# A change to a kernel

A Trainium2 kernel in raw Bass for eight cores. Each change is traced through the code before it is run; then its result is given, and at the end why.

## The inputs

From the reference program:

~~~python
kernel_name = 'mk_xattn_ffn_d2_seqx_r4_8a31a8'
~~~

The reference program's inputs, by name, type and shape, before any split over the cores:

~~~text
x: float32 [16, 256, 256]
ctx_768: float32 [16, 256, 192]
mask_BxS_bk0: bool [16, 256]
L0_xattn_q_w: float32 [256, 256]
L0_xattn_q_b: float32 [256]
L0_xattn_kv_w: float32 [192, 512]
L0_xattn_kv_b: float32 [512]
L0_xattn_proj_w: float32 [256, 256]
L0_xattn_proj_b: float32 [256]
L0_ffn_w_gate: float32 [704, 256]
L0_ffn_w_up: float32 [704, 256]
L0_ffn_w_down: float32 [256, 704]
L1_xattn_Wq: float32 [256, 256]
L1_xattn_Wkv: float32 [512, 192]
L1_ffn_ternary_weight: int32 [256, 256]
L1_ffn_bias: float32 [256]
L1_ffn_act_scale: float32 []
~~~

## The kernel

This version passes the check below. Parts that the changes do not touch are left out, as marked.

~~~python
from contextlib import ExitStack
import concourse.bass as bass
from concourse import mybir
F32 = mybir.dt.float32
F16 = mybir.dt.float16
I32 = mybir.dt.int32
U8 = mybir.dt.uint8
ALU = mybir.AluOpType
ACT = mybir.ActivationFunctionType
AX_X = mybir.AxisListType.X
CORES = 8
P = 128
BATCH, N, C = 16, 256, 256
B = BATCH // CORES
CC = 192
H, D = 16, 16
I = 704
BLK = 16
T = N // P
KC = C // P
CK = CC // 2
IC = 6
# ... lines 23 to 30 stand in the diff
EPS = 1e-5
# ... lines 32 to 40 stand in the diff
    rep = lambda a: a.unsqueeze(2).to_broadcast([P, n, BLK])
    need(step(vec.tensor_reduce(amax, wide(src), AX_X, ALU.max, apply_absolute_value=True)))
    need(step(vec.tensor_scalar(scale, amax, 1.0 / 6.0, 1e-12, ALU.mult, ALU.max)))
    s_inv = step(vec.reciprocal(inv, scale))
    s_scaled = step(vec.tensor_scalar(scaled, scale, gain, None, ALU.mult))
    need(s_inv)
    s_xn = step(vec.tensor_tensor(wide(f0), wide(src), rep(inv), ALU.mult))
    need(s_scaled)
    s_t1 = step(vec.scalar_tensor_tensor(t1, scaled, 2.0 ** 15 + 1, scaled, ALU.mult, ALU.subtract))
# ... lines 50 to 54 left out
    s_t = step(vec.tensor_scalar(f1, f1, 1.5 * 2.0 ** 22, 1.5 * 2.0 ** 22, ALU.mult, ALU.max))
    need(s_sh)
    step(vec.tensor_tensor(sl16, scaled, sh, ALU.subtract))
    s_sh16 = step(vec.tensor_copy(sh16, sh))
    need(s_t)
    s_sum = step(vec.scalar_tensor_tensor(f0, f0, 1.0 - 2.0 ** -22, f1, ALU.mult, ALU.add))
    need(s_sum)
    s_grid = step(vec.tensor_tensor(r16, f0, f1, ALU.subtract))
    need(s_grid)
# ... lines 64 to 71 stand in the diff
        sems = {}
        def sem(name):
            if name not in sems:
                sems[name] = ctx.enter_context(nc.semaphore(name))
            return sems[name]
        def sb(name, shape, dt=F32):
            return ctx.enter_context(nc.sbuf_tensor(name, shape, dt))
        def per_batch(name, shape, dt=F32):
            return [sb(f"{name}{b}", shape, dt) for b in batches]
        banks = ctx.enter_context(nc.psum_tensor("banks", [P, 8, 512], F32))
        bank = lambda n: banks[:, n, :]
# ... lines 83 to 87 left out
        w_kv0 = sb("w_kv0", [P, 2, 2 * C])
# ... lines 89 to 96 left out
        qb = sb("qb", [P, 2])
# ... lines 98 to 113 left out
        ctxT = per_batch("ctxT", [CK + 1, 2, N])
        m_in = per_batch("m_in", [P, T], U8)
        m_f = per_batch("m_f", [P, T])
        y = per_batch("y", [P, T, C])
        stats = {s: per_batch(f"stats_{s}", [P, T, 6]) for s in "PFQL"}
        mean_var = {s: per_batch(f"mean_var_{s}", [P, T, 2]) for s in "PFQL"}
        var_eps = {s: per_batch(f"var_eps_{s}", [P, T]) for s in "PFQL"}
        rstd = {s: per_batch(f"rstd_{s}", [P, T]) for s in "PFQL"}
# ... lines 122 to 134 stand in the diff
        x3b = per_batch("x3b", [P, T, C])
        f_grid = sb("f_grid", [P, T * C], F16)
        f_lo = per_batch("f_scale_lo", [P, 96], F16)
        f_q = per_batch("f_q", [P, 2, T, C], F16)
        f_qT = per_batch("f_qT", [P, 2, KC, N], F16)
# ... lines 140 to 144 left out
        l_x = [f_q[b][:, 0, :, :] for b in batches]
        l_xT = [f_qT[b][:, 0, :, :] for b in batches]
        fills = []
# ... lines 148 to 154 stand in the diff
                pe.wait_ge(sem(f"bank_read{at(name) % SHARED}"), at(name) // SHARED)
        def filled(ins, name):
            ins.then_inc(sem(f"bank_filled{at(name) % SHARED}"), 1)
        def wait_filled(eng, name):
            eng.wait_ge(sem(f"bank_filled{at(name) % SHARED}"), at(name) // SHARED + 1)
        def read(ins, name):
            ins.then_inc(sem(f"bank_read{at(name) % SHARED}"), 1)
        def wait_read(eng, name):
            eng.wait_ge(sem(f"bank_read{at(name) % SHARED}"), at(name) // SHARED + 1)
        rounds = [(l, b) for l in (0, 1) for b in batches]
        round_of = lambda l, b: rounds.index((l, b))
        halves_of = lambda name, rows=P: bank_of(name)[0:rows, :].rearrange("p (c n) -> p c n", c=2)
        block = ctx.enter_context(nc.Block())
        @block.tensor
        def _(pe):
            def transpose32(name, src):
                take_bank(pe, name)
                for c in range(KC):
                    for t in range(T):
                        last = nc.tensor.transpose(bank_of(name)[:, c * N + t * P:c * N + (t + 1) * P],
                                                   src[:, t, c * P:(c + 1) * P], ident[:, :])
                filled(last, name)
            def transpose16(name, srcs, rows=P):
                take_bank(pe, name)
                t16 = bank_of(name).bitcast(F16)
                for n, s in enumerate(srcs):
                    last = nc.tensor.transpose(t16[0:rows, n * P:(n + 1) * P], s, ident16[:, :])
                filled(last, name)
            def features(name, w, xT, rows):
                take_bank(pe, name)
                for m in range(2):
                    for c in range(2):
                        last = nc.tensor.matmul(bank_of(name)[:, m * N:(m + 1) * N],
# ... lines 188 to 190 left out
            def tokens(name, xT, w, rows, col):
                take_bank(pe, name)
                for t in range(T):
                    for c in range(2):
                        last = nc.tensor.matmul(bank_of(name)[:, t * C:(t + 1) * C],
                                                xT[0:rows[c], c, t * P:(t + 1) * P], w[0:rows[c], c, col:col + C],
                                                start=(c == 0), stop=(c == 1))
                filled(last, name)
            def product(dst, a, b, chunks):
                terms = [(p_a, p_b, c) for c in chunks for p_a, p_b in ((0, 0), (1, 0), (0, 1))]
                for n, (p_a, p_b, c) in enumerate(terms):
                    last = nc.tensor.matmul(dst, a(p_a, c), b(p_b, c), start=(n == 0), stop=(n == len(terms) - 1))
                return last
            def weight_t(n, p, k):
                pe.wait_ge(sem(("w_hi_ready", "w_lo_ready")[p]), n + 1)
                at_ = lambda c: (c * KC + k) * P if n < 2 else (k * IC + c) * P
                transpose16(f"W{n}{p}{k}", [w_parts[n % 2][:, p, at_(c):at_(c) + P] for c in range(IC)])
            def weight(n):
# ... lines 209 to 262 stand in the diff
                for t in range(T):
                    name = f"O{l}{b}{t}"
                    take_bank(pe, name)
                    for g in range(4):
                        last = nc.tensor.transpose(bank_of(name)[:, g * P:(g + 1) * P],
                                                   oT[:, g, t * P:(t + 1) * P], ident[:, :])
                    filled(last, name)
# ... lines 270 to 295 left out
            def down(t, b):
                name = f"DN{t}{b}"
                for p in range(2):
                    wait_read(pe, f"H{t}{p}{b}")
# ... lines 300 to 313 left out
            def linear(b):
# ... lines 315 to 317 left out
                take_bank(pe, name)
                for t in range(T):
                    for c in range(KC):
                        last = nc.tensor.matmul(bank_of(name)[:, t * C:(t + 1) * C],
# ... lines 322 to 333 stand in the diff
            for b in batches:
                pe.wait_ge(sem(f"loaded_ctx{b}"), 16)
                features(f"k0{b}", w_kv0, ctxT[b], (CK + 1, CK))
                pe.wait_ge(sem("loaded_q0"), 16)
                pe.wait_ge(sem(f"P_y{b}"), T)
# ... lines 339 to 372 stand in the diff
            gate_or_up("U", 0, 0, 0)
            o_rows(0, 1)
            weight_t(2, 1, 0)
            gate_or_up("G", 0, 1, 0)
            weight_t(2, 1, 1)
            gate_or_up("U", 0, 1, 0)
            project(1)
            tokens("v11", ctxT[1], w_kv1, (CK, CK), C)
# ... lines 381 to 391 left out
            query1_features(0)
            down(0, 1)
# ... lines 394 to 422 stand in the diff
        @block.sync
# ... lines 424 to 447 stand in the diff
                             ).then_inc(sem("out_stored"), 16)
            whole = I // P * P
            for b in batches:
                load(f"ctx{b}", ctxT[b][0:CK, :, :], ctx_t[b].rearrange("(c k) n -> k c n", k=CK))
                if b == 0:
                    load("kv0", w_kv0[0:CK, :, :], kv_w.rearrange("(c p) n -> p c n", p=CK))
                    load("kv0", w_kv0[CK:CK + 1, 0, :], kv_b.unsqueeze(0))
                load(f"x{b}", xr[b][:, :, :], x[b].rearrange("(t p) c -> p t c", p=P))
            load("q0", w_q0[:, :, :], q_w.rearrange("(c p) n -> p c n", p=P))
            with nc.allow_non_contiguous_dma(reason="256 biases, once"):
                load("qb", qb[:, :], q_b.rearrange("(c p) -> p c", p=P))
            sp.wait_ge(sem("pad_zeroed"), 2)
            load("gate", nat["gate"][:, 0:IC - 1, :], w_gate[0:whole, :].rearrange("(c p) n -> p c n", p=P))
# ... lines 461 to 486 stand in the diff
        @block.scalar
        def _(act):
            def load(name, dst, src):
                act.dma_start(dst, src).then_inc(sem(f"loaded_{name}"), 16)
            def copy(name, dst, src):
                wait_filled(act, name)
                read(nc.scalar.activation(dst, src, ACT.Copy), name)
            def parts_hi(w, l, b):
                name = f"{w}{l}{b}"
# ... lines 496 to 510 stand in the diff
                wait_filled(act, name)
                nc.scalar.activation(v_aug[l][b][:, :, :, 0:D],
                                     bank_of(name).rearrange("p (t h d) -> p t h d", t=T, h=H), ACT.Copy
                                     ).then_inc(sem(f"v_ready{l}{b}"), 1)
                act.wait_ge(sem(f"v_ready{l}{b}"), 1)
                act.sem_inc(sem(f"bank_read{at(name) % SHARED}"), 1)
            def weight_part(n, p, k):
                name = f"W{n}{p}{k}"
                t16 = bank_of(name).bitcast(F16)
                if n < 2:
                    copy(name, w_gu[:, p, k, n * I:(n + 1) * I], t16[:, 0:I])
                else:
                    copy(name, w_dn[:, p, :, k * P:(k + 1) * P],
                         t16[:, 0:IP].rearrange("p (c m) -> p c m", c=IC))
            def weight(n):
# ... lines 526 to 540 stand in the diff
                    wait_filled(act, "O{}{}{}".format(*rounds[r - 1], T - 1))
                act.wait_ge(sem("pv_done"), 4 * r + 2 * half + 2)
                nc.scalar.activation(oT[:, 2 * half:2 * half + 2, :],
                                     bank(O_BANK).rearrange("p (g n) -> p g n", g=2), ACT.Copy
                                     ).then_inc(sem("o_bank_read"), 1)
            def copy_max(l, b, f):
                copy(f"M{l}{b}{f}", m_T[l][b][:, f, :], bank_of(f"M{l}{b}{f}").bitcast(F16)[0:H, 0:N])
# ... lines 548 to 562 left out
            def quantized(b):
                copy(f"FT{b}", f_qT[b][:, :, :, :].rearrange("p a c n -> p (a c n)"), bank_of(f"FT{b}").bitcast(F16))
            def bring_table(func):
                nc.scalar.activation(rstd["P"][0][:, :], rstd["P"][1][:, :], func)
            def integers(b):
                copy(f"XI{b}", l_xT[b][:, :, :].rearrange("p c n -> p (c n)"),
                     bank_of(f"XI{b}").bitcast(F16)[:, 0:KC * N])
            for b in batches:
# ... lines 571 to 578 stand in the diff
            load("q1", w_q1[:, :, :], wq1_t.rearrange("(c p) n -> p c n", p=P))
            load("t", nat_t[:, :, :], wt_t.rearrange("(c p) n -> p c n", p=P))
            load("b1", b1[:, :], bias1.partition_broadcast(P))
            load("asc", asc[:, :], act_scale.partition_broadcast(P))
            with nc.allow_non_contiguous_dma(reason="256 bytes a sequence"):
                for b in batches:
# ... lines 585 to 612 stand in the diff
                weight_part(2, c, 1)
            transposed("OX1", 1)
            values_in(1, 1)
# ... lines 616 to 629 left out
            hidden(1, 1)
# ... lines 631 to 654 stand in the diff
            def inverse_deviation(s, b):
                pool.wait_ge(sem(f"{s}_ve{b}"), 1)
                nc.gpsimd.tensor_tensor(rstd[s][b][:, :], var_eps[s][b][:, :], minus_half[:, :], ALU.pow
                                        ).then_inc(sem(f"{s}_rstd{b}"), 1)
            def lo_product(lo, grid, scale, n):
                wide = lambda a: a.rearrange("p (b k) -> p b k", k=BLK)
                return nc.gpsimd.tensor_tensor(wide(lo), wide(grid),
                                               scale[:, 0:n].unsqueeze(2).to_broadcast([P, n, BLK]), ALU.mult)
            def weight(n, name, meanwhile=lambda: None):
                b3 = lambda a: a.rearrange("p (b k) -> p b k", k=BLK)
                src = nat[name][:, :, :].rearrange("p c n -> p (c n)")
                pool.wait_ge(sem("w_inv_ready"), n + 1)
                nc.gpsimd.tensor_tensor(b3(wf0[:, :]), b3(src), w_inv[n][:, :].unsqueeze(2).to_broadcast(
                    [P, IC * C // BLK, BLK]), ALU.mult).then_inc(sem("w_xn_ready"), 1)
                if n == 0:
                    pool.wait_ge(sem("w_xn_ready"), 1)
                    nc.gpsimd.memset(nat["down"][:, :, I:IP], 0.0).then_inc(sem("down_padded"), 1)
                meanwhile()
                pool.wait_ge(sem("w_step_ready"), n + 1)
                nc.gpsimd.tensor_tensor(wf0[:, :], wf0[:, :], wf1[:, :], ALU.add).then_inc(sem("w_rounded"), 1)
                pool.wait_ge(sem("w_rounded"), n + 1)
                nc.gpsimd.tensor_tensor(w_grid[n % 2][:, :], wf0[:, :], wf1[:, :], ALU.subtract
                                        ).then_inc(sem("w_grid_ready"), 1)
# ... lines 678 to 692 left out
            def biased(b):
                pool.wait_ge(sem("loaded_pb"), 16)
                pool.wait_ge(sem(f"P_y{b}"), T)
                for t in range(T):
                    ins = nc.gpsimd.tensor_tensor(xr[b][:, t, :], xr[b][:, t, :], pb[:, :], ALU.add)
                ins.then_inc(sem(f"xb_ready{b}"), 1)
            def add_bias(b):
                pool.wait_ge(sem("loaded_b1"), 16)
                pool.wait_ge(sem(f"x3_ready{b}"), T)
                for t in range(T):
                    ins = nc.gpsimd.tensor_tensor(x3b[b][:, t, :], xr[b][:, t, :], b1[:, :], ALU.add)
                ins.then_inc(sem(f"x3b_ready{b}"), 1)
# ... lines 705 to 711 left out
                                        ).then_inc(sem("ident_ready"), 1)
# ... lines 713 to 722 stand in the diff
            pool.wait_ge(sem("v_aug_zeroed"), 2 * B)
            for l in (0, 1):
                for b in batches:
                    nc.gpsimd.memset(v_aug[l][b][:, :, :, D:D + 1], 1.0).then_inc(sem("v_aug_ones"), 1)
            weight(0, "gate")
            weight_products(0)
            weight(1, "up", lambda: [biased(b) for b in batches])
# ... lines 730 to 748 left out
        def _(dve):
            chain = [0]
            def step(ins):
                chain[0] += 1
                ins.then_inc(sem("dve_chain"), 1)
                return chain[0]
            def need(n):
                dve.wait_ge(sem("dve_chain"), n)
            def normalize(s, src, b, factor=None, meanwhile=lambda: None):
# ... lines 758 to 760 left out
                for t in range(T):
                    need(aggr[t])
                    last = step(nc.vector.bn_aggr(mean_var[s][b][:, t, :], stats[s][b][:, t, :]))
# ... lines 764 to 769 left out
                if factor is not None:
                    last = step(nc.vector.tensor_tensor(rstd_f[s][b][:, :], r[:, :], factor, ALU.mult))
                    r = rstd_f[s][b]
                    need(last)
                for t in range(T):
                    nc.vector.tensor_scalar(y[b][:, t, :], src[:, t, :], mean_var[s][b][:, t, 0:1],
# ... lines 776 to 782 stand in the diff
                        ins = nc.vector.scalar_tensor_tensor(lo[:, m, :], bank_of(name)[:, m * N:(m + 1) * N],
                                                             qb[:, m:m + 1], hi[:, m, :], ALU.add, ALU.subtract)
                else:
                    ins = nc.vector.tensor_tensor(lo, halves_of(name), hi, ALU.subtract)
                read(ins, name)
            def weight_scale(n, name):
                dve.wait_ge(sem(f"loaded_{name}"), 16 if n == 2 else 32)
                amax, scale, t1, sh, scaled = [c[:, :] for c in w_small]
                src = nat[name][:, :, :].rearrange("p c n -> p (c n)").rearrange("p (b k) -> p b k", k=BLK)
# ... lines 792 to 799 left out
                need(s_scaled)
                need(step(vec.scalar_tensor_tensor(t1, scaled, 2.0 ** 15 + 1, scaled, ALU.mult, ALU.subtract)))
                need(step(vec.scalar_tensor_tensor(sh, scaled, 2.0 ** 15 + 1, t1, ALU.mult, ALU.subtract)))
                vec.tensor_tensor(w_lo[n][:, :], scaled, sh, ALU.subtract)
                vec.tensor_copy(w_hi[n][:, :], sh).then_inc(sem("w_scale_ready"), 1)
            def weight_step(n):
                dve.wait_ge(sem("w_xn_ready"), n + 1)
                need(step(nc.vector.tensor_scalar(wf1[:, :].bitcast(I32), wf0[:, :].bitcast(I32), 0x7F800000, None,
# ... lines 808 to 828 stand in the diff
                    wait_filled(dve, name)
                    o = bank_of(name).rearrange("p (h c) -> p h c", c=HB)
                    need(step(nc.vector.reciprocal(rsum[b][:, t, :], o[:, :, D])))
                    if l == 1:
                        wait_filled(dve, f"OX{b}")
                    nc.vector.tensor_tensor(o_n[b][:, t, :].rearrange("p (h d) -> p h d", h=H), o[:, :, 0:D],
                                            rsum[b][:, t, :].unsqueeze(2).to_broadcast([P, H, D]), ALU.mult
# ... lines 836 to 840 left out
                    dve.sem_inc(sem(f"bank_read{at(name) % SHARED}"), 1)
# ... lines 842 to 858 left out
            def hidden(t, c, b):
                wait_read(dve, f"G{t}{c}{b}")
# ... lines 861 to 866 left out
                dve.sem_inc(sem(f"bank_read{at(name) % SHARED}"), 1)
            def quantize_hidden(t, b):
                dve.wait_ge(sem(f"hid_ready{b}"), 2 * t + 2)
                if b > 0:
                    dve.wait_ge(sem(f"hq_lo{b - 1}"), t + 1)
                    for p in range(2):
                        wait_filled(dve, f"H{t}{p}{b - 1}")
# ... lines 874 to 896 left out
            def result(b):
                wait_filled(dve, f"LF{b}")
                dve.wait_ge(sem(f"x3b_ready{b}"), 1)
                nc.vector.scalar_tensor_tensor(
                    y[b][:, :, :].rearrange("p t c -> p (t c)"), bank_of(f"LF{b}"), asc[:, 0:1],
                    x3b[b][:, :, :].rearrange("p t c -> p (t c)"), ALU.mult, ALU.add).then_inc(sem(f"res_ready{b}"), 1)
                dve.wait_ge(sem(f"res_ready{b}"), 1)
# ... lines 904 to 910 stand in the diff
                if b == 0:
                    parts_lo("k", 0, b)
            parts_lo("q", 0, 0)
            weight_scale(0, "gate")
# ... lines 915 to 927 stand in the diff
            quantize_input(0)
# ... lines 929 to 931 left out
            need(step(nc.vector.tensor_scalar(asc[:, :], asc[:, :], 1e-5, None, ALU.max)))
            need(step(nc.vector.reciprocal(asc_inv[:, :], asc[:, :])))
# ... lines 934 to 953 left out
            parts_lo("k", 1, 1)
# ... lines 955 to 964 stand in the diff
            outputs(1, 1)
            integers(1)
            result(1)
_INS = ["x", "ctx_768", "mask_BxS_bk0", "L0_xattn_q_w", "L0_xattn_q_b", "L0_xattn_kv_w", "L0_xattn_kv_b",
        "L0_xattn_proj_w", "L0_xattn_proj_b", "L0_ffn_w_gate", "L0_ffn_w_up", "L0_ffn_w_down", "L1_xattn_Wq",
# ... lines 970 to 975 stand in the diff
    from concourse import mybir as _mybir
# ... lines 977 to 979 left out
    for name in _INS:
        a = _np.asarray(inputs[name])
        if name in _TRANSPOSED:
# ... lines 983 to 988 stand in the diff
                part = part.view(_np.int32)
            arrays[f"in_{name}"] = part
        args.append(nc.dram_tensor(f"in_{name}", part.shape, _mybir.dt.from_np(part.dtype),
                                   kind="ExternalInput").ap())
    args.append(nc.dram_tensor("out_0", (B, N, C), F32, kind="ExternalOutput").ap())
    two_layers(nc, *args)
    r = _run(nc, per_core, core_ids=list(range(CORES)))
    return _np.concatenate([r.results[core]["out_0"] for core in range(CORES)], axis=0)
~~~

## The check

Each version is built for the chip and then run in the instruction-level simulator with its race detector on. The run must end, and the outputs must be finite and agree with the reference within bounds. A version can fail by a data race, a semaphore race, a deadlock, NaN or inf, wrong values, a read of memory that it has not written, or a refusal by the build. The simulator fills memory that was never written with NaN and refuses most reads of bytes that still belong to an earlier tile. The race detector takes semaphore waits and drains, with what follows from them, as order. Queue order serves between TensorE's matmuls and transposes, except in the row-tile case below; on another engine it does not order a compute instruction's write after an earlier compute instruction's read, whatever the distance. It also counts as data races, when nothing orders them, two engines on one PSUM bank and 32-partition quadrant, reads included; two matmuls from different row tiles of one tiling mode into one bank and quadrant; and two Pool instructions in which different Q7 cores both read or both write the same 16 partitions, the cores being counted from each operand's start partition. A wait on an engine's compute instruction covers its earlier compute instructions. Most reads of SBUF or PSUM bytes last written under another tensor's name are refused, padding included.

## Change 1, to the kernel above

~~~diff
--- before.py
+++ after.py
@@ -23,8 +23,11 @@
 IP = IC * P
 GC = I // 2
 HB = 32
-SROW = 4 * D
-MROW = 96
+NP = H // 2
+HALF = NP // 2
+HROW = P // 2
+SROW = 3 * D
+MROW = SROW + 2
 MSC = 64.0
 MSC_PAIR = 2.0 ** 41 * (1 + 0x5400 / 2.0 ** 23)
 SCALE = float(D) ** -0.5
@@ -32,9 +35,9 @@
 WS = 64.0
 HS = 16.0
 MAGIC = 1.5 * 2.0 ** 23
-SHARED = 3
-FIRST_SHARED = 5
-O_BANK = 4
+SHARED = 7
+O_BANK = 7
+LAG = 7
 def fp4_quantize(vec, step, need, src, n, small, f0, f1, r16, hi, gain, product=None):
     amax, scale, inv, t1, sh, scaled, sh16, sl16 = [c[:, 0:n] for c in small]
     wide = lambda a: a.rearrange("p (b k) -> p b k", k=BLK)
@@ -64,8 +67,6 @@
     return vec.tensor_tensor(wide(hi), wide(r16), rep(sh16), ALU.mult)
 def two_layers(nc, x, ctx_t, mask, q_w, q_b, kv_w, kv_b, proj_w, proj_b, w_gate, w_up, w_down,
                wq1_t, wkv1_t, wt_t, bias1, act_scale, out):
-    parts_dram = {(w, l, b): nc.dram_tensor(f"{w}{l}{b}_parts", [2, H, D, N], F16, kind="Internal").ap()
-                  for w in "qk" for l in (0, 1) for b in range(B)}
     mask = mask.bitcast(U8)
     batches = range(B)
     with ExitStack() as ctx:
@@ -122,13 +123,12 @@
         rstd_f = {s: per_batch(f"rstd_f_{s}", [P, T]) for s in "QL"}
         yT = per_batch("yT", [P, KC, N])
         parts = {w: per_batch(f"{w}_parts", [P, 2, 2, N], F16) for w in "qk"}
-        stack = {w: per_batch(f"{w}_stack", [P, H, N], F16) for w in "qk"}
+        stack = {w: per_batch(f"{w}_stack", [P, NP, N], F16) for w in "qk"}
         v_aug = [per_batch(f"v_aug{l}", [P, T, H, HB]) for l in (0, 1)]
-        negmax = [per_batch(f"negmax{l}", [P, T, H]) for l in (0, 1)]
-        m_parts = [per_batch(f"m_parts{l}", [P, 2, T, 2, H // 2], F16) for l in (0, 1)]
+        negmax = [per_batch(f"negmax{l}", [P, T, 2, NP]) for l in (0, 1)]
+        m_parts = [per_batch(f"m_parts{l}", [P, 2, T, 2, 2, HALF], F16) for l in (0, 1)]
         m_T = [per_batch(f"m_T{l}", [H, 2, N], F16) for l in (0, 1)]
         probs = sb("probs", [P, 8, T * N])
-        max_rows = probs[0:2, 0:H * N // 2 // (T * N), :].rearrange("p s n -> p (s n)").bitcast(F16)
         oT = sb("oT", [P, 4, N])
         rsum = per_batch("rsum", [P, T, H])
         o_n = per_batch("o_n", [P, T, C])
@@ -148,7 +148,7 @@
         def at(name):
             return fills.index(name)
         def bank_of(name):
-            return bank(FIRST_SHARED + at(name) % SHARED)
+            return bank(at(name) % SHARED)
         def take_bank(pe, name):
             fills.append(name)
             if at(name) >= SHARED:
@@ -209,54 +209,64 @@
                 for p in range(2):
                     for k in range(2):
                         weight_t(n, p, k)
-            def scores(l, b, ns):
-                for n in ns:
-                    t, pair, g = n % T, n // T, round_of(l, b) * 16 + n
-                    if g >= 2:
-                        pe.wait_ge(sem("max_taken"), g - 1)
-                    for k in range(2):
-                        h = 2 * pair + k
-                        last = nc.tensor.matmul(bank(g % 2)[:, k * N:(k + 1) * N],
-                                                stack["q"][b][0:MROW, h, t * P:(t + 1) * P],
-                                                stack["k"][b][0:MROW, h, :], start=True, stop=True)
-                    last.then_inc(sem("scores_ready"), 1)
-            def scores_t(l, b, h):
-                g = round_of(l, b) * H + h
-                if g >= 2:
-                    pe.wait_ge(sem("probs_ready"), g - 1)
+            def scores(l, b, p):
+                names = [f"S{l}{b}{2 * p + j}" for j in range(2)]
+                for name in names:
+                    take_bank(pe, name)
+                for t in range(T):
+                    for j, name in enumerate(names):
+                        rows = slice(j * HROW, j * HROW + SROW)
+                        last = nc.tensor.matmul(bank_of(name)[:, t * N:(t + 1) * N],
+                                                stack["q"][b][rows, p, t * P:(t + 1) * P],
+                                                stack["k"][b][rows, p, :], start=True, stop=True)
+                        if t == T - 1:
+                            filled(last, name)
+            def scores_t(l, b, p):
+                if p % HALF == 0:
+                    pe.wait_ge(sem(f"m_stack{l}{b}{p // HALF}"), 32)
+                    pe.wait_ge(sem(f"ones_set{b}"), 1)
+                names = [f"T{l}{b}{2 * p + j}" for j in range(2)]
+                for name in names:
+                    take_bank(pe, name)
                 for c in range(T):
-                    last = nc.tensor.matmul(bank(2 + h % 2)[:, c * N:(c + 1) * N],
-                                            stack["k"][b][:, h, c * P:(c + 1) * P],
-                                            stack["q"][b][:, h, :], start=True, stop=True)
-                last.then_inc(sem("sT_filled"), 1)
-            def values(l, b, g, c):
+                    for j, name in enumerate(names):
+                        rows = slice(j * HROW, j * HROW + MROW)
+                        last = nc.tensor.matmul(bank_of(name)[:, c * N:(c + 1) * N],
+                                                stack["k"][b][rows, p, c * P:(c + 1) * P],
+                                                stack["q"][b][rows, p, :], start=True, stop=True)
+                        if c == T - 1:
+                            filled(last, name)
+            def values(l, b, g):
                 G = round_of(l, b) * 4 + g
-                if c == 0:
-                    pe.wait_ge(sem("probs_ready"), 4 * G + 4)
-                    if G >= 2 and G % 2 == 0:
-                        pe.wait_ge(sem("o_bank_read"), G // 2)
-                for j in range(4):
-                    h = 4 * g + j
-                    last = nc.tensor.matmul(bank(O_BANK)[j * HB:(j + 1) * HB, (g % 2) * N:(g % 2 + 1) * N],
-                                            v_aug[l][b][:, c, h, :], probs[:, h % 8, c * N:(c + 1) * N],
-                                            start=(c == 0), stop=(c == T - 1), skip_group_check=True)
-                if c == T - 1:
-                    last.then_inc(sem("pv_done"), 1)
-            def attend(l, b, g, between=()):
-                if g in (0, 2):
-                    pe.wait_ge(sem(f"m_stack{l}{b}{g // 2}"), 16)
                 if g == 0:
                     pe.wait_ge(sem(f"v_ready{l}{b}"), 1)
                 for j in range(4):
-                    if g < 4:
-                        scores_t(l, b, 4 * g + j)
-                    if j < len(between):
-                        between[j]()
-                    if g > 0 and j in (1, 2):
-                        values(l, b, g - 1, j - 1)
+                    wait_read(pe, f"T{l}{b}{4 * g + j}")
+                if G >= 2 and G % 2 == 0:
+                    pe.wait_ge(sem("o_bank_read"), G // 2)
+                for c in range(T):
+                    for j in range(4):
+                        h = 4 * g + j
+                        last = nc.tensor.matmul(bank(O_BANK)[j * HB:(j + 1) * HB, (g % 2) * N:(g % 2 + 1) * N],
+                                                v_aug[l][b][:, c, h, :], probs[:, h % 8, c * N:(c + 1) * N],
+                                                start=(c == 0), stop=(c == T - 1), skip_group_check=True)
+                last.then_inc(sem("pv_done"), 1)
+            def attend(l, n):
+                if n < B * NP:
+                    if n % NP == 0:
+                        stack_ready(l, n // NP)
+                    scores(l, n // NP, n % NP)
+                if n % HALF == 0 and 0 < n <= B * NP:
+                    u = n // HALF - 1
+                    max_t(l, u // 2, u % 2)
+                m = n - LAG
+                if 0 <= m < B * NP:
+                    scores_t(l, m // NP, m % NP)
+                if m % 2 == 0 and 2 <= m <= B * NP:
+                    values(l, (m - 2) // NP, (m - 2) % NP // 2)
             def max_t(l, b, f):
                 pe.wait_ge(sem(f"m_parts_ready{l}{b}"), f + 1)
-                transpose16(f"M{l}{b}{f}", [m_parts[l][b][:, f, t, :, :].rearrange("p c h -> p (c h)")
+                transpose16(f"M{l}{b}{f}", [m_parts[l][b][:, f, t].rearrange("p j c h -> p (j c h)")
                                             for t in range(T)], H)
             def o_rows(l, b):
                 pe.wait_ge(sem("o_bank_read"), 2 * (round_of(l, b) + 1))
@@ -322,12 +332,9 @@
                                                 l_xT[b][:, c, t * P:(t + 1) * P], w_t[:, c, :],
                                                 start=(c == 0), stop=(c == KC - 1))
                 filled(last, name)
-            def stacks_ready(l, b):
+            def stack_ready(l, b):
                 for w in "kq":
-                    pe.wait_ge(sem(f"{w}{l}_stack{b}"), 64)
-                pe.wait_ge(sem(f"rows_set{b}"), 16)
-                pe.wait_ge(sem(f"stack_zeroed{b}"), 2)
-            step = lambda l, b, n: lambda: scores(l, b, [n])
+                    pe.wait_ge(sem(f"{w}{l}_stack{b}"), 96)
             pe.wait_ge(sem("ctx_ones"), B)
             pe.wait_ge(sem("loaded_kv0"), 32)
             pe.wait_ge(sem("ident_ready"), 2)
@@ -339,34 +346,32 @@
                 transpose32(f"PX{b}", y[b])
                 wait_read(pe, f"PX{b}")
                 features(f"q0{b}", w_q0, yT[b], (P, P))
-            for b in batches:
-                tokens(f"v0{b}", ctxT[b], w_kv0, (CK + 1, CK), C)
-            stacks_ready(0, 0)
-            scores(0, 0, range(0, 9))
+            attend(0, 0)
+            attend(0, 1)
+            tokens("v00", ctxT[0], w_kv0, (CK + 1, CK), C)
+            attend(0, 2)
+            attend(0, 3)
+            tokens("v01", ctxT[1], w_kv0, (CK + 1, CK), C)
+            attend(0, 4)
+            attend(0, 5)
             pe.wait_ge(sem("loaded_kv1"), 16)
             tokens("v10", ctxT[0], w_kv1, (CK, CK), C)
-            max_t(0, 0, 0)
-            scores(0, 0, range(9, 16))
-            stacks_ready(0, 1)
-            scores(0, 1, range(0, 2))
-            max_t(0, 0, 1)
-            attend(0, 0, 0, [step(0, 1, n) for n in range(2, 5)])
-            attend(0, 0, 1, [step(0, 1, n) for n in range(5, 8)])
-            weight(0)
-            max_t(0, 1, 0)
-            attend(0, 0, 2, [step(0, 1, n) for n in range(8, 11)])
-            attend(0, 0, 3, [step(0, 1, n) for n in range(11, 14)])
-            attend(0, 0, 4, [step(0, 1, n) for n in range(14, 16)])
+            for n in range(6, 11):
+                attend(0, n)
+            for n, p, k in ((11, 0, 0), (12, 0, 1), (13, 1, 0), (14, 1, 1)):
+                weight_t(0, p, k)
+                attend(0, n)
+            attend(0, 15)
+            attend(0, 16)
+            attend(0, 17)
             o_rows(0, 0)
-            max_t(0, 1, 1)
-            attend(0, 1, 0)
+            for n in range(18, 21):
+                attend(0, n)
             project(0)
-            attend(0, 1, 1)
+            for n in range(21, 24):
+                attend(0, n)
             weight(1)
-            attend(0, 1, 2)
-            attend(0, 1, 3)
             gate_up(0)
-            attend(0, 1, 4)
             weight_t(2, 0, 0)
             gate_or_up("G", 0, 0, 0)
             weight_t(2, 0, 1)
@@ -394,29 +399,21 @@
             features("k11", w_kv1, ctxT[1], (CK, CK))
             hidden_t(1, 1)
             down(1, 1)
-            stacks_ready(1, 0)
-            scores(1, 0, range(0, 2))
+            attend(1, 0)
+            attend(1, 1)
             query1(1)
-            scores(1, 0, range(2, 4))
+            attend(1, 2)
             query1_features(1)
-            scores(1, 0, range(4, 9))
-            max_t(1, 0, 0)
-            scores(1, 0, range(9, 16))
-            attend(1, 0, 0, [lambda: None, lambda: stacks_ready(1, 1), step(1, 1, 0), step(1, 1, 1)])
-            max_t(1, 0, 1)
-            attend(1, 0, 1, [step(1, 1, n) for n in range(2, 5)])
-            attend(1, 0, 2, [step(1, 1, n) for n in range(5, 9)])
-            attend(1, 0, 3, [step(1, 1, 9), lambda: max_t(1, 1, 0), step(1, 1, 10), step(1, 1, 11)])
-            attend(1, 0, 4, [step(1, 1, n) for n in range(12, 16)])
+            for n in range(3, 18):
+                attend(1, n)
             o_rows(1, 0)
-            attend(1, 1, 0)
-            max_t(1, 1, 1)
-            attend(1, 1, 1)
+            for n in range(18, 21):
+                attend(1, n)
             integers_t(0)
-            attend(1, 1, 2)
+            attend(1, 21)
             linear(0)
-            attend(1, 1, 3)
-            attend(1, 1, 4)
+            for n in range(22, 24):
+                attend(1, n)
             o_rows(1, 1)
             integers_t(1)
             linear(1)
@@ -424,24 +421,29 @@
         def _(sp):
             def load(name, dst, src):
                 sp.dma_start(dst, src).then_inc(sem(f"loaded_{name}"), 16)
-            def store_parts(w, l, b):
-                wait_read(sp, f"{w}{l}{b}")
-                sp.dma_start(parts_dram[w, l, b].rearrange("c (m h) d t -> (h d) c m t", m=2),
-                             parts[w][b][:, :, :, :]).then_inc(sem(f"{w}{l}_stored{b}"), 16)
             def fill_stack(w, l, b):
-                sp.wait_ge(sem(f"stack_zeroed{b}"), 2)
-                sp.wait_ge(sem(f"{w}{l}_stored{b}"), 16)
-                if l > 0:
-                    sp.wait_ge(sem("sT_filled"), H * (round_of(0, b) + 1))
-                for s in range(4):
-                    part = s % 2 if w == "k" else s // 2
-                    sp.dma_start(stack[w][b][s * D:(s + 1) * D, :, :],
-                                 parts_dram[w, l, b][part].rearrange("h d t -> d h t")
-                                 ).then_inc(sem(f"{w}{l}_stack{b}"), 16)
+                if l == 0:
+                    if w == "k":
+                        sp.wait_ge(sem(f"ones_set{b}"), 1)
+                else:
+                    for j in range(2):
+                        wait_read(sp, f"T0{b}{H - 2 + j}")
+                for part in range(2):
+                    if part == 0:
+                        sp.wait_ge(sem(f"{w}{l}_hi{b}"), 2 if (w, l) == ("q", 0) else 1)
+                    else:
+                        wait_read(sp, f"{w}{l}{b}")
+                    for s in {("k", 0): (0, 1), ("k", 1): (2,), ("q", 0): (0, 2), ("q", 1): (1,)}[w, part]:
+                        for j in range(2):
+                            row = j * HROW + s * D
+                            sp.dma_start(stack[w][b][row:row + D, :, :], parts[w][b][:, part, j, :]
+                                         ).then_inc(sem(f"{w}{l}_stack{b}"), 16)
             def load_max(l, b, f):
                 wait_read(sp, f"M{l}{b}{f}")
-                sp.dma_start(stack["q"][b][MROW:MROW + 2, f * H // 2:(f + 1) * H // 2, :],
-                             m_T[l][b][:, f, :]).then_inc(sem(f"m_stack{l}{b}{f}"), 16)
+                for j in range(2):
+                    row = j * HROW + SROW
+                    sp.dma_start(stack["q"][b][row:row + 2, f * HALF:(f + 1) * HALF, :],
+                                 m_T[l][b][j * H // 2:(j + 1) * H // 2, f, :]).then_inc(sem(f"m_stack{l}{b}{f}"), 16)
             def store(b):
                 sp.wait_ge(sem(f"res_ready{b}"), 1)
                 sp.dma_start(out[b].rearrange("(t p) c -> p t c", p=P), y[b][:, :, :]
@@ -461,26 +463,18 @@
             load("gate", nat["gate"][0:I - whole, IC - 1, :], w_gate[whole:I, :])
             load("up", nat["up"][:, 0:IC - 1, :], w_up[0:whole, :].rearrange("(c p) n -> p c n", p=P))
             load("up", nat["up"][0:I - whole, IC - 1, :], w_up[whole:I, :])
-            sp.wait_ge(sem("max_rows_set"), 1)
             for b in batches:
                 for w in "kq":
-                    store_parts(w, 0, b)
                     fill_stack(w, 0, b)
-                    if w == "k":
-                        sp.dma_start(stack["k"][b][MROW:MROW + 2, :, :], max_rows.rearrange("p (h n) -> p h n", h=H)
-                                     ).then_inc(sem(f"rows_set{b}"), 16)
             for b in batches:
                 for f in range(2):
                     load_max(0, b, f)
             for w, b in (("k", 0), ("q", 0), ("k", 1)):
-                store_parts(w, 1, b)
                 fill_stack(w, 1, b)
-            store_parts("q", 1, 1)
-            load_max(1, 0, 0)
             fill_stack("q", 1, 1)
-            load_max(1, 0, 1)
-            for f in range(2):
-                load_max(1, 1, f)
+            for b in batches:
+                for f in range(2):
+                    load_max(1, b, f)
             for b in batches:
                 store(b)
             sp.wait_ge(sem("out_stored"), 16 * B)
@@ -496,15 +490,14 @@
                 wait_filled(act, name)
                 hi = parts[w][b][:, 0, :, :]
                 if l > 0:
-                    act.wait_ge(sem(f"{w}0_stored{b}"), 16)
+                    act.wait_ge(sem(f"{w}0_stack{b}"), 96)
                 if name[0:2] == "q0":
                     act.wait_ge(sem("loaded_qb"), 16)
                     for m in range(2):
-                        ins = nc.scalar.activation(hi[:, m, :], bank_of(name)[:, m * N:(m + 1) * N],
-                                                   ACT.Identity, bias=qb[:, m:m + 1])
+                        nc.scalar.activation(hi[:, m, :], bank_of(name)[:, m * N:(m + 1) * N], ACT.Identity,
+                                             bias=qb[:, m:m + 1]).then_inc(sem(f"{w}{l}_hi{b}"), 1)
                 else:
-                    ins = nc.scalar.activation(hi, halves_of(name), ACT.Copy)
-                ins.then_inc(sem(f"{w}{l}_hi{b}"), 1)
+                    nc.scalar.activation(hi, halves_of(name), ACT.Copy).then_inc(sem(f"{w}{l}_hi{b}"), 1)
             def values_in(l, b):
                 act.wait_ge(sem("v_aug_ones"), 2 * B)
                 name = f"v{l}{b}"
@@ -526,15 +519,24 @@
                 for p in range(2):
                     for k in range(2):
                         weight_part(n, p, k)
-            def exp(l, b, g, heads=range(4)):
-                for h in (4 * g + j for j in heads):
-                    n = round_of(l, b) * H + h
-                    act.wait_ge(sem("sT_filled"), n + 1)
-                    G = n // 4
-                    if n % 4 == 0 and G >= 2:
+            def exp(l, b, p):
+                for h in (2 * p, 2 * p + 1):
+                    name = f"T{l}{b}{h}"
+                    G = round_of(l, b) * 4 + h // 4
+                    wait_filled(act, name)
+                    if h % 4 == 0 and G >= 2:
                         act.wait_ge(sem("pv_done"), G - 1)
-                    nc.scalar.activation(probs[:, h % 8, :], bank(2 + h % 2), ACT.Exp, scale=SCALE
-                                         ).then_inc(sem("probs_ready"), 1)
+                    read(nc.scalar.activation(probs[:, h % 8, :], bank_of(name), ACT.Exp, scale=SCALE), name)
+            def attend(l, n):
+                if n % HALF == 0 and 0 < n <= B * NP:
+                    u = n // HALF - 1
+                    copy_max(l, u // 2, u % 2)
+                m = n - LAG
+                if 0 <= m < B * NP:
+                    exp(l, m // NP, m % NP)
+                if m >= 5 and (m - 5) % HALF == 0:
+                    u = (m - 5) // HALF
+                    copy_o(l, u // 2, u % 2)
             def copy_o(l, b, half):
                 r = round_of(l, b)
                 if r > 0:
@@ -571,8 +573,6 @@
                 parts_hi("k", 0, b)
                 transposed(f"PX{b}", b)
                 parts_hi("q", 0, b)
-            for b in batches:
-                values_in(0, b)
             load("kv1", w_kv1[0:CK, :, :], wkv1_t.rearrange("(c p) n -> p c n", p=CK))
             load("pj", w_pj[:, :, :], proj_w.rearrange("(c p) n -> p c n", p=P))
             load("pb", pb[:, :], proj_b.partition_broadcast(P))
@@ -585,28 +585,25 @@
                     load(f"m{b}", m_in[b][:, :], mask[b].rearrange("(t p) -> p t", p=P))
             act.wait_ge(sem("down_padded"), 1)
             load("down", nat["down"][:, :, 0:I], w_down.rearrange("(c p) n -> p c n", p=P))
+            values_in(0, 0)
+            values_in(0, 1)
+            for n in range(4, 6):
+                attend(0, n)
             values_in(1, 0)
-            copy_max(0, 0, 0)
-            copy_max(0, 0, 1)
-            exp(0, 0, 0)
-            exp(0, 0, 1)
-            weight(0)
-            copy_max(0, 1, 0)
-            exp(0, 0, 2)
-            copy_o(0, 0, 0)
-            exp(0, 0, 3)
-            copy_o(0, 0, 1)
-            copy_max(0, 1, 1)
-            exp(0, 1, 0)
+            for n in range(6, 11):
+                attend(0, n)
+            for n, p, k in ((11, 0, 0), (12, 0, 1), (13, 1, 0), (14, 1, 1)):
+                weight_part(0, p, k)
+                attend(0, n)
+            for n in range(15, 21):
+                attend(0, n)
             transposed("OX0", 0)
-            exp(0, 1, 1)
+            for n in range(21, 24):
+                attend(0, n)
             weight(1)
-            exp(0, 1, 2)
-            copy_o(0, 1, 0)
-            exp(0, 1, 3)
             quantized(0)
             bring_table(ACT.Silu)
-            copy_o(0, 1, 1)
+            attend(0, 24)
             for c in range(2):
                 weight_part(2, c, 0)
                 silu_of(0, c, 0)
@@ -631,24 +628,11 @@
             bring_table(ACT.Exp)
             transposed("QX1", 1)
             parts_hi("q", 1, 1)
-            copy_max(1, 0, 0)
-            exp(1, 0, 0)
-            copy_max(1, 0, 1)
-            exp(1, 0, 1)
-            exp(1, 0, 2)
-            copy_o(1, 0, 0)
-            exp(1, 0, 3, range(0, 2))
-            copy_max(1, 1, 0)
-            exp(1, 0, 3, range(2, 4))
-            copy_o(1, 0, 1)
-            exp(1, 1, 0)
-            copy_max(1, 1, 1)
-            exp(1, 1, 1)
+            for n in range(4, 21):
+                attend(1, n)
             integers(0)
-            exp(1, 1, 2)
-            copy_o(1, 1, 0)
-            exp(1, 1, 3)
-            copy_o(1, 1, 1)
+            for n in range(21, 25):
+                attend(1, n)
             integers(1)
         @block.gpsimd
         def _(pool):
@@ -713,10 +697,8 @@
             nc.gpsimd.memset(nat["gate"][:, IC - 1, :], 0.0).then_inc(sem("pad_zeroed"), 1)
             nc.gpsimd.memset(nat["up"][:, IC - 1, :], 0.0).then_inc(sem("pad_zeroed"), 1)
             for b in batches:
-                for w in "kq":
-                    nc.gpsimd.memset(stack[w][b][:, :, :].bitcast(F32), 0.0).then_inc(sem(f"stack_zeroed{b}"), 1)
-                    if w == "k":
-                        inverse_deviation("P", b)
+                nc.gpsimd.memset(stack["k"][b][:, :, :].bitcast(F32), MSC_PAIR).then_inc(sem(f"ones_set{b}"), 1)
+                inverse_deviation("P", b)
             for l in (0, 1):
                 for b in batches:
                     nc.gpsimd.memset(v_aug[l][b][:, :, :, D:HB], 0.0).then_inc(sem("v_aug_zeroed"), 1)
@@ -776,7 +758,7 @@
                                             r[:, t:t + 1], ALU.subtract, ALU.mult).then_inc(sem(f"{s}_y{b}"), 1)
             def parts_lo(w, l, b):
                 name = f"{w}{l}{b}"
-                dve.wait_ge(sem(f"{w}{l}_hi{b}"), 1)
+                dve.wait_ge(sem(f"{w}{l}_hi{b}"), 2 if (w, l) == ("q", 0) else 1)
                 hi, lo = parts[w][b][:, 0, :, :], parts[w][b][:, 1, :, :]
                 if name[0:2] == "q0":
                     for m in range(2):
@@ -808,21 +790,23 @@
                                                   ALU.bitwise_and)))
                 nc.vector.tensor_scalar(wf1[:, :], wf1[:, :], 1.5 * 2.0 ** 22, 1.5 * 2.0 ** 22, ALU.mult, ALU.max
                                         ).then_inc(sem("w_step_ready"), 1)
-            def maxima(l, b, ns):
-                for n in ns:
-                    t, pair, g = n % T, n // T, round_of(l, b) * 16 + n
-                    dve.wait_ge(sem("scores_ready"), g + 1)
-                    nc.vector.tensor_reduce(negmax[l][b][:, t, 2 * pair:2 * pair + 2],
-                                            bank(g % 2).rearrange("p (h k) -> p h k", h=2), AX_X, ALU.max,
-                                            negate=True).then_inc(sem("max_taken"), 1)
-                    if n in (7, 15):
-                        max_parts(l, b, n // 8)
+            def maxima(l, b, f):
+                for p in range(f * HALF, (f + 1) * HALF):
+                    for j in range(2):
+                        name = f"S{l}{b}{2 * p + j}"
+                        wait_filled(dve, name)
+                        read(nc.vector.tensor_reduce(negmax[l][b][:, :, j, p],
+                                                     bank_of(name).rearrange("p (t k) -> p t k", t=T), AX_X,
+                                                     ALU.max, negate=True), name)
+                max_parts(l, b, f)
             def max_parts(l, b, f):
-                dve.wait_ge(sem("max_taken"), round_of(l, b) * 16 + 8 * f + 8)
-                dst, src = m_parts[l][b][:, f], negmax[l][b][:, :, f * H // 2:(f + 1) * H // 2]
-                need(step(nc.vector.tensor_scalar(dst[:, :, 0, :], src, 1.0 / MSC, None, ALU.mult)))
-                nc.vector.scalar_tensor_tensor(dst[:, :, 1, :], src, 1.0 / MSC, dst[:, :, 0, :],
-                                               ALU.mult, ALU.subtract).then_inc(sem(f"m_parts_ready{l}{b}"), 1)
+                for h in range(f * H // 2, (f + 1) * H // 2):
+                    wait_read(dve, f"S{l}{b}{h}")
+                src = negmax[l][b][:, :, :, f * HALF:(f + 1) * HALF].rearrange("p t j h -> p (t j) h")
+                hi, lo = [m_parts[l][b][:, f, :, :, c, :].rearrange("p t j h -> p (t j) h") for c in range(2)]
+                need(step(nc.vector.tensor_scalar(hi, src, 1.0 / MSC, None, ALU.mult)))
+                nc.vector.scalar_tensor_tensor(lo, src, 1.0 / MSC, hi, ALU.mult, ALU.subtract
+                                               ).then_inc(sem(f"m_parts_ready{l}{b}"), 1)
             def outputs(l, b):
                 for t in range(T):
                     name = f"O{l}{b}{t}"
@@ -904,7 +888,6 @@
                 dve.sem_inc(sem(f"bank_read{at(f'LF{b}') % SHARED}"), 1)
             for b in batches:
                 nc.vector.memset(ctxT[b][CK:CK + 1, 0, :], 1.0).then_inc(sem("ctx_ones"), 1)
-            nc.vector.memset(max_rows.bitcast(F32), MSC_PAIR).then_inc(sem("max_rows_set"), 1)
             for b in batches:
                 dve.wait_ge(sem(f"loaded_x{b}"), 16)
                 normalize("P", xr[b], b)
@@ -915,13 +898,13 @@
             parts_lo("k", 0, 1)
             parts_lo("q", 0, 1)
             weight_step(0)
-            maxima(0, 0, range(0, 8))
+            maxima(0, 0, 0)
             weight_scale(1, "up")
-            maxima(0, 0, range(8, 16))
+            maxima(0, 0, 1)
             weight_step(1)
-            maxima(0, 1, range(0, 8))
+            maxima(0, 1, 0)
             weight_scale(2, "down")
-            maxima(0, 1, range(8, 16))
+            maxima(0, 1, 1)
             weight_step(2)
             outputs(0, 0)
             add_projection(0)
@@ -955,10 +938,10 @@
             add_down(0, 1)
             add_down(1, 1)
             query1(1)
-            maxima(1, 0, range(0, 4))
             parts_lo("q", 1, 1)
-            maxima(1, 0, range(4, 16))
-            maxima(1, 1, range(0, 16))
+            for b in batches:
+                for f in range(2):
+                    maxima(1, b, f)
             outputs(1, 0)
             integers(0)
             result(0)
@@ -970,6 +953,7 @@
         "L1_xattn_Wkv", "L1_ffn_ternary_weight", "L1_ffn_bias", "L1_ffn_act_scale"]
 _SPLIT = _INS[0:3]
 _TRANSPOSED = ["ctx_768", "L1_xattn_Wq", "L1_xattn_Wkv", "L1_ffn_ternary_weight"]
+_PAIRED = ["L0_xattn_q_w", "L0_xattn_q_b", "L0_xattn_kv_w", "L0_xattn_kv_b", "L1_xattn_Wq", "L1_xattn_Wkv"]
 def kernel(**inputs):
     import numpy as _np
     import concourse.bacc as _bacc
@@ -983,6 +967,9 @@
             a = _np.swapaxes(a, -1, -2)
         if name == "L1_ffn_act_scale":
             a = a.reshape(1)
+        if name in _PAIRED:
+            a = _np.concatenate([a[..., 0:C].reshape(a.shape[:-1] + (NP, 2, D)).swapaxes(-1, -3)
+                                 .swapaxes(-2, -3).reshape(a.shape[:-1] + (C,)), a[..., C:]], axis=-1)
         for core, arrays in enumerate(per_core):
             part = _np.ascontiguousarray(a[core * B:(core + 1) * B] if name in _SPLIT else a)
             if part.dtype == _np.bool_:
~~~

### Trace

1. The hunks in diff order:
   - Constants: NP=8, HALF=4, HROW=64, SROW=48, MROW=50. SHARED goes 3→7 (banks 0–6), O_BANK 4→7, LAG=7.
   - `parts_dram` removed; `stack` halved to [P, 8, N]; `negmax` and `m_parts` reshaped; `max_rows` removed.
   - `bank_of` is now `at(name) % 7`.
   - PE: `scores` and `scores_t` take shared banks S…/T… in pairs, on rows 0:48/64:112 and 0:50/64:114. `values`, `attend` and the issue order are rewritten.
   - SP: `fill_stack` copies SBUF to SBUF, 6 DMAs each; `load_max` issues two DMAs.
   - ACT: `exp`, `attend` and the order change; `q0` counts 2 on its hi semaphore.
   - Pool: memset of `stack["k"]` with 64.0 pairs (`ones_set`).
   - DVE: `maxima` and `max_parts` rewritten; layer 1 order changed.
   - Host: `_PAIRED` permutes Q/K columns.

2. Do the permuted columns match the stack? `reshape((NP, 2, D))`, then `swapaxes(-1,-3)` and `swapaxes(-2,-3)`, give order (j, d, p). Column j·128 + d·8 + p holds head 2p+j, dim d. So half m is j and the partition is d·8+p. The copy of `parts[w][b][:, part, j, :]` ([128, 256]) into `stack[row:row+D]` ([16, 8, 256]) walks (d, p, n) on both sides. V columns, `a[..., C:]`, stay put. The shapes differ with equal element counts, as did the old `load_max` copy ([16, 256] into [2, 8, 256]), which the builder accepted. This holds.

3. Are all stack rows written before they are read? k takes hi, hi, lo at s=0,1,2; q takes hi, lo, hi. The products are hi·hi, hi·lo, lo·hi; only lo·lo, about 2^-22 relative, is lost. DMA counts are k 4+2=6 and q 4+2=6, so 96, matching `wait_ge(sem(f"{w}{l}_stack{b}"), 96)`. k rows 48–49 keep the memset: MSC_PAIR is bit pattern 0x54005400, two fp16 64.0. q rows 48–49 come from `load_max`, two DMAs, so 32, which `scores_t` awaits. `scores` reads only 48 rows. Row j·8+c·4+h of `m_T` matches `"p j c h -> p (j c h)"` and lands in [2, 4, 256] as (c, h). No unwritten byte is read.

4. Are the rewrites in layer 1 ordered? `fill_stack` with l=1 waits for reads of T0{b}14 and T0{b}15, which follow every layer 0 score matmul of that batch. `parts_hi` waits on `{w}0_stack{b}` at 96 before overwriting `parts`. `parts_lo` waits on the new hi count, 2 for q0, which the two activations supply. Closed.

5. Do row tiles 0 and 64 meet in one bank? The two names of a pair take consecutive positions, hence different banks. Both t (or c) of a name use one row tile. A later fill of that bank waits on `bank_read`, after a reader that waited on `bank_filled`. The PSUM page's collision between row tiles does not arise. In each name the second `start=True` clears bits, not data, and nothing accumulates there.

6. Are `probs` and the O bank safe? `exp` at h%4==0 waits `pv_done` ≥ G-1, freeing group G-2's four slots. `values` waits for reads of its four T names and, for even G≥2, `o_bank_read` ≥ G//2. In layer 0 ACT calls `copy_o` at n=12, 16, 20, 24, needing `pv_done` 2, 4, 6, 8. PE issues values at n=9, 11, 13, 15, 17, 19, 21, 23. G=2 at n=13 needs the copy of n=12, which needs PE only up to n=12. Consistent.

7. Does the ring of seven run in layer 0? Positions: k00 0, PX0 1, q00 2, k01 3, PX1 4, q01 5, S000/S001 6/7, S002/S003 8/9, v00 10, S004/S005 11/12, S006/S007 13/14, v01 15, S008/S009 16/17, M000 18, S00 10/11 19/20, v10 21.
   - Position 7 needs k00 read, and 12 needs q01 read; DVE does both before `maxima(0, 0, 0)`.
   - Position 17 needs v00. ACT reads it after `down_padded`, which comes from Pool after `weight_scale(0)`, itself free of v00.
   - Middle: T000 at 26 needs 19. S010 at 28 needs v10. S012 at 33 needs T000, read by ACT at n=7.
   - Late: M011 at 66 needs 59 and `m_parts_ready`, after S01 15 at 63.
   - ACT follows PE's order v00, v01, M000, v10, T…, and the W parts precede the same n.
   
   The printed lines give no cycle here.

8. Does the ring run at the start of layer 1? PE issues `attend(1, 0)`, `attend(1, 1)`, `query1(1)`, `attend(1, 2)`, `query1_features(1)`. Let X be the position of S100; n=0,1,2 adds neither M nor T names.
   - `attend(1, 0)`: S100 at X, S101 at X+1.
   - `attend(1, 1)`: S102 at X+2, S103 at X+3.
   - `query1(1)`: QX1 at X+4. Its body is left out, but ACT's `transposed("QX1", 1)` in the same place, just before `parts_hi("q", 1, 1)`, consumes such a fill.
   - `attend(1, 2)`: S104 at X+5, S105 at X+6.
   - `query1_features(1)`: q11 at X+7.
   
   X+7 is the same bank as X whatever X is. `take_bank` for q11 therefore waits until S100 has been read.

9. Who reads S100, and when? Only DVE's `maxima(1, 0, 0)`, through `read(nc.vector.tensor_reduce(...), name)`. The DVE order after the change is `query1(1)`, `parts_lo("q", 1, 1)`, then the loop over `maxima(1, b, f)`. `parts_lo("q", 1, 1)` opens with `dve.wait_ge(sem("q1_hi1"), 1)`. That increment comes from ACT's `parts_hi("q", 1, 1)`, which first does `wait_filled(act, "q11")`.
   The cycle is: PE's q11 fill waits for DVE to read S100; DVE waits for q1_hi1; ACT waits for q11. The old order put `maxima(1, 0, range(0, 4))` before `parts_lo`, and scores then had banks of their own, so the removed line mattered.

10. Can anything break this cycle? Another increment of that bank's `bank_read` would have to come from a later fill of the bank, and q11 is the next one. ACT cannot run ahead: its attends for layer 1 follow `parts_hi("q", 1, 1)`. Only a QX1 filled before `attend(1, 0)` would put q11 at X+6, and PE's `query1(1)` call stands after `attend(1, 1)`, so the printed order speaks against it.

11. Remaining places. `max_parts` waits on its own reads, and the strides of (t j) merge (16 and 8). SBUF use shrinks. ACT reads start at partition 0, and matmul rows start at 0 or 64, which the Trainium skill's TensorE page allows. Left-out lines could rely on the narrower ring for order between engines; nothing printed shows it.

12. Weighing: layout, values and bank sharing hold as printed. The ring at the start of layer 1 takes seven fills, S100 to S105 and QX1, and then asks for an eighth, whose reader order is circular. It is met on every schedule. The forecast is a deadlock, with PE stopped at the bank for q11, DVE at q1_hi1 and ACT at the fill of q11.

Verdict before the run: it deadlocks (chance of passing: 4 in 100).

### Result

The version deadlocked.

~~~text
DeadlockException: Deadlock detected!
simulate(): machine quiescent with 31 timeline(s) still parked — deadlock:
  core 0 I-1354: parked on SemWait { wait: SyncWait { sync_type: semaphore, id: 181, ant_name: Some("q1_hi1"), wait_mode: sem_ge_imm, wait_value: Some(1), wait_reg: None }, receive_overhead_ns: 0 }
  core 0 I-1601: parked on SemWait { wait: SyncWait { sync_type: semaphore, id: 119, ant_name: Some("bank_filled6"), wait_mode: sem_ge_imm, wait_value: Some(20), wait_reg: None }, receive_overhead_ns: 4 }
  core 0 I-1792: parked on SemWait { wait: SyncWait { sync_type: semaphore, id: 220, ant_name: Some("L_ve0"), wait_mode: sem_ge_imm, wait_value: Some(1), wait_reg: None }, receive_overhead_ns: 35 }
  core 0 I-2330: parked on SemWait { wait: SyncWait { sync_type: semaphore, id: 181, ant_name: Some("q1_hi1"), wait_mode: sem_ge_imm, wait_value: Some(1), wait_reg: None }, receive_overhead_ns: 7 }
[cut]
~~~

## Trying a fix

Step 9 found this fault. I-1354 (SP, `fill_stack("q", 1, 1)`) and I-2330 (DVE, `parts_lo`) lack `q1_hi1`; I-1601 (ACT) waits for `bank_filled6` at 20, position 139, likely q11. The PE's wait is cut. Filling q11 before S104 and S105 needs no bank of S100.

~~~diff
--- before.py
+++ after.py
@@ -403,6 +403,6 @@
             attend(1, 1)
             query1(1)
+            query1_features(1)
             attend(1, 2)
-            query1_features(1)
             for n in range(3, 18):
                 attend(1, n)
~~~

From S100 at X, q11 now stands at X+5, so ACT and DVE can finish its parts before `maxima(1, 0, 0)`. S105 at X+7 then waits for S100, whose read needs nothing later than S100. The later printed fills, M100, the T names, O, XI and LF, show no second cycle. The remaining risk is a race or wrong values that the deadlock hid, above all in left-out lines written for a ring of three banks. Chance of passing: 85 in 100.

The patched version passed the check.

The patched version passed, so the circle was the fault and no second one hid behind it; it was not run on a chip. It cures the fault and gives up only S104 and S105 being issued before q11. The forecast says of S100 that its "read needs nothing later than S100". It needs q11 at X+5, through `parts_lo("q", 1, 1)`; what counts is that q11 precedes S105. X+5 rests on PE's left-out `query1(1)` filling only QX1. DVE's order is another place to mend.

## Why change 1 failed

The rule comes from the code: `bank_of` gives a fill the bank `at(name) % SHARED`, and `take_bank` holds it until the fill seven places earlier has been read. That reader must not stand behind a wait that needs the new fill. Before the change the scores used banks 0 and 1 with `scores_ready` and `max_taken`, outside the ring, and `maxima(1, 0, range(0, 4))` stood before `parts_lo("q", 1, 1)`. A chip would hang too: the Trainium skill's page on debugging hangs names unsatisfiable semaphore waits as a cause (not run).

The trace in hindsight. Step 9 decided it, on the count of step 8. Step 8 rested on the left-out body of PE's `query1(1)`, and step 10 argued QX1's place from the call order. The result supports both without printing them: the message allows a q11 at position 139 but does not itself place S100 or QX1, and the patched version, which only moves q11 ahead of S104 and S105, passes. Step 11's doubt about left-out lines that relied on the narrower ring is answered, for this check, by that pass.

To carry over. When fills that had banks of their own join a shared ring, count the fills from each one to the fill that reuses its bank, and check that its reader does not stand, on its own queue, behind a wait that needs that later fill.
